# A change to a kernel

A Trainium2 kernel in raw Bass. Each change is traced through the code before it is run; then its result is given, and at the end why.

## The inputs

From the reference program:

~~~python
kernel_name = 'mk_decoder_postln_d2_seqx_r4_c6d460'
~~~

The reference program's inputs, by name, type and shape:

~~~text
x: float32 [4, 512, 512]
ctx_1024: float32 [4, 512, 256]
L0_attn_q_w: float32 [512, 512]
L0_attn_q_b: float32 [512]
L0_attn_k_w: float32 [512, 512]
L0_attn_k_b: float32 [512]
L0_attn_v_w: float32 [512, 512]
L0_attn_v_b: float32 [512]
L0_attn_o_w: float32 [512, 512]
L0_attn_o_b: float32 [512]
L0_xattn_in_proj_w: float32 [512, 256]
L0_xattn_conv_w: float32 [512, 1, 4]
L0_xattn_conv_b: float32 [512]
L0_xattn_x_proj_w: float32 [48, 512]
L0_xattn_dt_proj_w: float32 [512, 16]
L0_xattn_dt_proj_b: float32 [512]
L0_xattn_A_log: float32 [512, 16]
L0_xattn_D: float32 [512]
L0_ffn_w_fc: float32 [1280, 512]
L0_ffn_w_proj: float32 [512, 1280]
L1_attn_weight_qkv: float32 [768, 512]
L1_attn_weight_proj: float32 [512, 512]
L1_xattn_Wq: float32 [512, 2048]
L1_xattn_Wk: float32 [256, 2048]
L1_xattn_Wv: float32 [256, 2048]
L1_xattn_Wo: float32 [2048, 512]
L1_xattn_gq: float32 [128]
L1_xattn_gk: float32 [128]
L1_ffn_lut: float32 [16]
L1_ffn_gate_idx: int32 [1376, 512]
L1_ffn_up_idx: int32 [1376, 512]
L1_ffn_down_idx: int32 [512, 1376]
~~~

## The kernel

This version passes the check below. Parts that the changes do not touch are left out, as marked.

~~~python
from contextlib import ExitStack
import numpy as np
import concourse.bass as bass
from concourse import mybir
F32 = mybir.dt.float32
F32R = mybir.dt.float32r
I32 = mybir.dt.int32
U32 = mybir.dt.uint32
ALU = mybir.AluOpType
ACT = mybir.ActivationFunctionType
AX = mybir.AxisListType
P = 128
B, S, D = 4, 512, 512
KD = D // P
NT = S // P
# ... lines 16 to 26 left out
XH, XD = 16, 128
XI = XH * XD
F1 = 1376
KF1 = (F1 + P - 1) // P
FR1 = F1 - (KF1 - 1) * P
LUT = 16
NIDX = 3 * D * F1
# ... lines 34 to 40 stand in the diff
HR = 6
SBUF_END = 229344
LN_EPS = 1e-5
START = 1
STORED0 = 16
def after(c, per, k):
    return c * per + k
# ... lines 48 to 59 left out
def build(nc, io, stages=5):
# ... lines 61 to 64 left out
    wkv_dram = nc.dram_tensor("wkv_dram", [XH // 4, 2, P, 2 * KC * 4 * XD], F32).ap()
    kept = [nc.dram_tensor(f"x{n}_dram", [B, S, D], F32).ap() for n in range(1, 6)]
    with ExitStack() as ctx:
# ... lines 68 to 71 left out
        bank = [ctx.enter_context(nc.psum_tensor(f"bank{i}", [P, 512], F32)) for i in range(8)]
        sb = Space(nc, 16512)
        ident = sb("ident", [P, P])
        ones = sb("ones", [P, P])
        blockmask = sb("blockmask", [P, P])
        hmask = sb("hmask", [P, 4, H0])
        hexp = sb("hexp", [H0, D])
        xc = sb("xc", [P, 2, NT, D])
        xT_at = sb.at
        xT = sb("xT", [P, KD, S])
        xo = sb("xo", [P, NT, D])
        rsum = sb("rsum", [P, 2, D])
        st6 = sb("st6", [P, 2, 8])
        mv = sb("mv", [P, 2, 2])
        rstd = sb("rstd", [P, 2, 4])
        mhalf = sb("mhalf", [P, 16])
        shared_end = sb.at
        consts_in = sem("consts_in")
        passed = sem("passed")
        ones_set = sem("ones_set")
        x_loaded = [sem("x_loaded0"), sem("x_loaded1")]
        ln_sum = sem("ln_sum")
        ln_stats = sem("ln_stats")
        ln_moments = sem("ln_moments")
        ln_eps = sem("ln_eps")
        ln_rstd = sem("ln_rstd")
        ln_shift = sem("ln_shift")
        ln_out = sem("ln_out")
# ... lines 100 to 102 left out
        v_full = sem("v_full")
# ... lines 104 to 199 left out
        PER_A = [0, 4 + KF0, 16, len(TILES4) // B, 4 + KF1]
        RING = [2, 4, 4, 3, 4]
        PER_V = [0, 4, 4, 4 * XH + 4, KF1 + 4]
        PER_T = [8, 4, 4, 4, 4]
        A0, V0, T0 = ([sum(per[:n]) * B for n in range(6)] for per in (PER_A, PER_V, PER_T))
# ... lines 205 to 208 left out
        def hold(eng):
            eng.sem_inc(passed, 1)
        def ln_first(dve, T, k, free, psum, x, scalar=None):
# ... lines 212 to 222 left out
        def ln_pool(pool, T, k):
            pool.wait_ge(ln_moments, START + T + 1)
            hold(pool)
            pool.tensor_scalar(rstd[:, k, 1:2], mv[:, k, 1:2], LN_EPS, None, ALU.add).then_inc(ln_eps, 1)
            pool.wait_ge(ln_eps, START + T + 1)
            pool.tensor_tensor(rstd[:, k, 0:1], rstd[:, k, 1:2], mhalf[:, 0:1], ALU.pow).then_inc(ln_rstd, 1)
# ... lines 229 to 251 left out
        A = s1("A", [P, KI, NST])
# ... lines 253 to 321 left out
        s4 = Space(nc, shared_end)
        oT = s4("oT", [P, XH, S]); woh = s4("woh", [P, 2, D])
        oT_end = s4.at
        s5w = Space(nc, oT_end)
        v4 = s4("v4", [P, 2, NT, 4 * XD])
        kt4 = s4("kt4", [P, NT, 4 * XD])
        q_hi = s4("q_hi", [P, S], F32R); q_lo = s4("q_lo", [P, S], F32R)
        k_hi = s4("k_hi", [P, S], F32R); k_lo = s4("k_lo", [P, S], F32R)
        rq = s4("rq", [P, 2, 2, 4]); kss = s4("kss", [P, NT, 4])
        o_hi3 = Space(nc, s4.at)("o_hi3", [P, 2, S], F32R); o_lo3 = Space(nc, s4.at + 2 * 4 * S)("o_lo3", [P, 2, S], F32R)
# ... lines 332 to 338 stand in the diff
        ctx4 = s4("ctx4", [P, KC, S]); g2 = s4("g2", [P, 4]); lut = s4("lut_sb", [P, LUT])
        ctx_hi = s4("ctx_hi", [P, KC, S], F32R); ctx_lo = s4("ctx_lo", [P, KC, S], F32R)
        wxq = s4("wxq", [P, 2, KD, P])
        wxk = s4("wxk", [P, KC, 4 * XD]); wxk_s = s4("wxk_s", [P, 2, KC, 4 * XD], F32R)
        wxv = s4("wxv", [P, KC, 4 * XD]); wxv_s = s4("wxv_s", [P, 2, KC, 4 * XD], F32R)
        s3w = Space(nc, s4.at)
        wqkv = s3w("wqkv", [P, KD, QKV]); wpr = s3w("wpr", [P, KD, D])
        sq = s4("sq", [P, S]); kr = s4("kr", [P, S])
        x_hi3 = Space(nc, xT_at)("x_hi3", [P, KD, S], F32R); x_lo3 = s4("x_lo3", [P, KD, S], F32R)
        wxq_s = s4("wxq_s", [P, 2, 2, KD, P], F32R)
# ... lines 349 to 358 left out
        GROUPS = XH // 4
# ... lines 360 to 362 left out
        k_sum = sem("k_sum"); k_mean = sem("k_mean"); k_pow = sem("k_pow"); k_scaled = sem("k_scaled")
# ... lines 364 to 376 left out
        lut_step = sem("lut_step"); w_out = [sem("w_out0"), sem("w_out1")]; h5_ready = sem("h5_ready")
# ... lines 378 to 394 left out
        def _(sp):
# ... lines 396 to 470 left out
            if stages >= 4:
# ... lines 472 to 506 left out
                def back_wxkv(c, g):
                    if g:
                        sp.wait_ge(a_done, max(evicted4(c, "v", g - 1, 3), evicted4(c, "k", g - 1, 3)))
                    else:
                        sp.wait_ge(a_done, evicted4(c - 1, "k", GROUPS - 1, 3))
                    sp.wait_ge(wxv_stored, START + 16 * GROUPS)
                    sp.dma_start(wxv_s[:, :, :, :].rearrange("p e k n -> p (e k n)").bitcast(F32), wkv_dram[g, 0, :, :]).then_inc(wxv_back, 16)
                    sp.wait_ge(wxk_stored, START + 16 * GROUPS)
# ... lines 515 to 523 left out
                def load_idx(n):
                    if n >= 2:
                        sp.wait_ge(lut_step, START + 19 * (n - 1))
                    sp.dma_start(idx[:, n % 2, :], io["idx"][bass.ds(n, 1), :, :].rearrange("a p n -> p (a n)")).then_inc(idx_in[n % 2], 16)
                def store_unit(n):
                    sp.wait_ge(lut_step, START + 19 * (n + 1))
                    sp.dma_start(w_dram.rearrange("(u p n) -> u p n", p=P, n=UL)[bass.ds(n, 1), :, :]
                                 .rearrange("a p n -> p (a n)"), val[:, 4 * (n % 2), :]).then_inc(w_out[n % 2], 16)
# ... lines 532 to 536 left out
                for c in range(B):
                    for p in (c % 2,):
                        if c == 0:
                            sp.wait_ge(stored, STORED0 + 32 * B + 16 * (B - 1))
                            sp.wait_ge(ln_sum, START + T0[3] - 2 * 4)
                            sp.dma_start(xc[:, 0, 0:NT - 1, :], rows_of(kept[2], 0)[:, 0:NT - 1, :]).then_inc(x_first, 16)
                            sp.wait_ge(stored, STORED0 + 48 * B)
                            sp.dma_start(xc[:, 0, NT - 1:NT, :], rows_of(kept[2], 0)[:, NT - 1:NT, :]).then_inc(x_loaded[0], 16)
                            load_wxk(1)
                            load_wxv(1)
                        for hh in range(XH):
                            g, n = hh // 4, FIRST[c] + sum(LUTS[c][:hh // 4])
                            if hh % 4 == 0:
                                load_idx(n)
                                if g and LUTS[c][g - 1] == 2:
# ... lines 552 to 558 stand in the diff
                                    store_wxq(0)
                                    store_wxkv(0)
                                if hh + 1 < XH:
# ... lines 562 to 564 left out
                                if hh % 4 == 3 and hh // 4 + 1 < GROUPS:
                                    store_wxkv(hh // 4 + 1)
                                if hh % 4 == 3 and hh // 4 + 2 < GROUPS:
# ... lines 568 to 579 left out
                                back_wxkv(c + 1, 0)
                        if c == B - 1 and stages >= 5:
                            load_chunk(4, 0, 0, rows_of)
# ... lines 583 to 595 stand in the diff
            if stages >= 5:
                for c in range(1, B):
                    load_chunk(4, c, c % 2, rows_of)
            sp.wait_ge(stored, STORED0 + 16 * B * stages)
        @block.tensor
        def _(pe):
# ... lines 602 to 876 left out
            if stages >= 4:
# ... lines 878 to 898 left out
                def keys(c, g, tiles):
                    pe.wait_ge(ctx_split, START + c + 1)
                    if c:
                        pe.wait_ge(wxk_back, START + 16 * after(c - 1, GROUPS, g + 1))
# ... lines 903 to 909 left out
                def values(c, g):
                    pe.wait_ge(ctx_split, START + c + 1)
                    if c:
                        pe.wait_ge(wxv_back, START + 16 * after(c - 1, GROUPS, g + 1))
# ... lines 914 to 920 left out
                def turn_x(c, ks):
                    if c:
                        pe.wait_ge(x_loaded[c % 2], START + x_count(3, c // 2))
                    else:
                        pe.wait_ge(x_first, START + 32)
                        pe.wait_ge(ln_out, START + T0[2] + 4 * (B - 1) + 1)
                    for k in ks:
                        d = bank4(c, "x", k)
                        for t in range(NT):
                            x = xc[:, c % 2, t, :] if c or t < NT - 1 else xo[:, 0, :]
                            m = pe.transpose(d[:, t * P:(t + 1) * P], x[:, k * P:(k + 1) * P], ident[:, :])
                        m.then_inc(a_full, 1)
                def queries(c, hh):
# ... lines 934 to 939 left out
                    pe.wait_ge(x3_split, START + after(c, KD, KD))
                    d = bank4(c, "q", hh)
                    three4(d[:, :], [p for k in range(KD) for p in (
# ... lines 943 to 949 stand in the diff
                    m.then_inc(a_full, 1)
                def query_squares(c, hh):
                    ready4(c, "q", hh)
# ... lines 953 to 956 left out
                def scores(c, hh):
                    pe.wait_ge(q_split, START + after(c, XH, hh + 1))
                    pe.wait_ge(k_split, START + after(c, XH, hh + 1))
                    for t in range(NT):
                        if c and hh == 0:
                            pe.wait_ge(ln_sum, START + T0[3] + after(c - 1, 4, t + 1))
# ... lines 963 to 976 left out
                def out_rounded(c, hh):
                    pe.wait_ge(o_split, START + after(c, XH, hh + 1))
                    for t in range(NT):
# ... lines 980 to 983 left out
                        if hh == XH - 1:
                            m.then_inc(v_full, 1)
# ... lines 986 to 1094 left out
        def _(act):
# ... lines 1096 to 1176 left out
            for c in range(B):
                more = c + 1 < B
                for U in range(NU):
# ... lines 1180 to 1182 left out
                    for n in range(2):
                        G = 2 * (c * NU + U) + n
                        act.wait_ge(scanned, START + max(0, G - 1))
                        act.activation(bank[2 + n][:, :], dt[:, c % 2, et, :], ACT.Exp,
                                       scale=A[:, et, 2 * w + n:2 * w + n + 1]).then_inc(dA_ready, 1)
# ... lines 1188 to 1276 left out
            if stages >= 3:
# ... lines 1278 to 1295 left out
                def exps(c, b):
                    s = sce[:, b * H0:(b + 1) * H0, 0:b + 1]
                    act.wait_ge(sm_sub, START + after(c, B, b + 1))
                    act.activation(s, s, ACT.Exp, scale=float(HD) ** -0.5).then_inc(sm_exp, 1)
# ... lines 1300 to 1311 left out
                for c in range(B):
# ... lines 1313 to 1317 left out
                    if c == B - 1 and stages >= 4:
                        act.wait_ge(ctx4_loaded, START + 16)
                        act.activation(ctx_hi[:, :, :], ctx4[:, :, :], ACT.Copy).then_inc(ctx_rounded, 1)
                        act.wait_ge(wxk_loaded, START + 16)
                        act.activation(wxk_hi, wxk[:, :, :], ACT.Copy).then_inc(wxk_rounded, 1)
                        act.wait_ge(wxv_loaded, START + 16)
                        act.activation(wxv_hi, wxv[:, :, :], ACT.Copy).then_inc(wxv_rounded, 1)
# ... lines 1325 to 1336 left out
            if stages >= 4:
                act.wait_ge(stage_loaded[3], START + L0[3])
                for c in range(B):
                    for p in (c % 2,):
                        def got(*name):
# ... lines 1342 to 1350 stand in the diff
                        def x_rounded3(c, ks):
                            for k in ks:
                                bring(x_hi3[:, k, :], got(c, "x", k))
# ... lines 1354 to 1357 left out
                        def turned_keys(c, hh):
                            act.wait_ge(g2_ready, START + 1)
                            act.wait_ge(k_split, START + after(c, XH, hh))
                            bring(kr[:, :], got(c, "kT", hh), scale=g2[:, 2:3])
                            act.wait_ge(a_done, evicted4(c, "kT", hh))
                            act.activation(k_hi[:, :], kr[:, :], ACT.Copy).then_inc(k_rounded, 1)
                        def exps(hh):
                            for t in range(NT):
                                act.wait_ge(nmax_ready, START + after(c, 4 * XH, 4 * hh + t + 1))
                                act.activation(p4[:, t, :], bank[4 + t][:, :], ACT.Exp, bias=sm4[:, 4 + t:5 + t],
                                               scale=rq[:, hh % 2, 1, t:t + 1], accum_out=sm4[:, 8 + t:9 + t]).then_inc(p_exp, 1)
                        def round_wxq(n):
# ... lines 1370 to 1372 left out
                            act.activation(wxq_hi[:, n % 2, :, :], wxq[:, n % 2, :, :], ACT.Copy).then_inc(wxq_rounded, 1)
                        def round_wxk(n):
                            act.wait_ge(wxk_loaded, START + 16 * (n + 1))
                            act.wait_ge(wxk_stored, START + 16 * n)
                            act.activation(wxk_hi, wxk[:, :, :], ACT.Copy).then_inc(wxk_rounded, 1)
                        def round_wxv(n):
                            act.wait_ge(wxv_loaded, START + 16 * (n + 1))
                            act.wait_ge(wxv_stored, START + 16 * n)
                            act.activation(wxv_hi, wxv[:, :, :], ACT.Copy).then_inc(wxv_rounded, 1)
                        def round_ctx(n):
                            act.wait_ge(ctx4_loaded, START + 16 * (n + 1))
                            act.activation(ctx_hi[:, :, :], ctx4[:, :, :], ACT.Copy).then_inc(ctx_rounded, 1)
                        def round_out(hh):
# ... lines 1386 to 1389 left out
                            act.activation(o_hi3[:, hh % 2, :], oT[:, hh, :], ACT.Copy)
                            if hh == 0:
                                act.wait_ge(a_full, evicted4(c, "o", XH - 1))
                            act.activation(w_hi3[:, hh % 2, :], woh[:, hh % 2, :], ACT.Copy).then_inc(o_rounded, 1)
                        if c == 0:
                            act.wait_ge(v_full, START + V0[3])
                            round_wxq(0)
                            round_wxq(1)
                            keys(0, 0, range(NT))
                            values(0, 0)
                            x_rounded3(0, range(KD))
# ... lines 1401 to 1406 stand in the diff
                            if hh:
                                bring(oT[:, hh - 1, :], got(c, "o", hh - 1))
                            if c == 0 and hh + 2 < XH:
                                round_wxq(hh + 2)
                            if c == 0 and hh % 4 == 0 and hh // 4 + 1 < GROUPS:
                                round_wxv(hh // 4 + 1)
                            if c == 0 and hh % 4 == 1 and hh // 4 + 1 < GROUPS:
# ... lines 1414 to 1443 left out
                            values(c + 1, 0)
            if stages >= 5:
                act.wait_ge(a_done, START + A0[4])
# ... lines 1447 to 1453 stand in the diff
                    n, k = slices[j]
                    act.dma_start((wg, wu)[n][:, k, :], wd[n, :].rearrange("(k p n) -> p k n", p=P, n=F1)[:, k, :])\
                        .then_inc(slice_in[j % 2], 16)
# ... lines 1457 to 1463 left out
                for j, (n, k) in enumerate(slices):
# ... lines 1465 to 1467 left out
                    act.activation((wg_hi, wu_hi)[n][:, k, :], (wg, wu)[n][:, k, :], ACT.Copy).then_inc(w_rounded, 1)
# ... lines 1469 to 1472 left out
                for c in range(B):
                    for f, f0, fw in tiles(F1):
# ... lines 1475 to 1477 left out
                        if c == 0:
# ... lines 1479 to 1481 left out
                            act.activation(wdn_hi[0:fw, f, :], wdn[0:fw, f, :], ACT.Copy).then_inc(down_rounded, 1)
# ... lines 1483 to 1487 left out
                        elif c:
                            act.wait_ge(v_full, START + V0[4] + after(c, PER_V[4], 0))
                        act.activation(h5_hi[0:fw, f % HR5, :], h5[0:fw, f % 2, :], ACT.Copy).then_inc(h5_rounded, 1)
# ... lines 1491 to 1493 left out
        def _(dve):
            def norms(n, c, psum_of, x_of, dst_of, k0, v0, scalar=None, between=()):
                def first(t):
                    dve.wait_ge(v_full, START + V0[n] + after(c, PER_V[n], v0 + t + 1))
                    ln_first(dve, T0[n] + after(c, PER_T[n], k0 + t), t % 2, T0[n] + after(c, PER_T[n], max(0, k0 + t - 1)), psum_of(t), x_of(t), scalar)
                def last(t):
                    ln_last(dve, T0[n] + after(c, PER_T[n], k0 + t), t % 2, dst_of(t))
                first(0)
                for step in between:
                    step()
                for t in range(1, NT):
                    first(t)
                    last(t - 1)
                last(NT - 1)
# ... lines 1508 to 1532 left out
            def minus_rest(c, m):
                two = slice(2 * m, 2 * m + 2)
                dve.wait_ge(sp_p, START + after(c, 2, m + 1))
                dve.scalar_tensor_tensor(e_t[:, two, :], one_e[:, two, :], -1.0, e_t[:, two, :], ALU.add, ALU.subtract).then_inc(sp_s, 1)
            def logs_rest(c):
                dve.wait_ge(sp_l, START + c + 1)
                for m in range(2):
                    two = slice(2 * m, 2 * m + 2)
                    dve.tensor_tensor(e_t[:, two, :], one_e[:, two, :], e_t[:, two, :], ALU.subtract).then_inc(sp_a, 1)
            def add_relu(c):
                for m in range(2):
                    two = slice(2 * m, 2 * m + 2)
# ... lines 1545 to 1696 left out
            if stages >= 3:
                dve.wait_ge(stage_loaded[2], START + L0[2])
                for c in range(B):
                    for p in (c % 2,):
# ... lines 1701 to 1770 left out
                        elif stages >= 4:
                            dve.wait_ge(ctx_rounded, START + 1)
                            dve.tensor_tensor(ctx_lo[:, :, :], ctx4[:, :, :], ctx_hi[:, :, :], ALU.subtract).then_inc(ctx_split, 1)
                            dve.wait_ge(wxk_rounded, START + 1)
                            dve.tensor_tensor(wxk_lo, wxk[:, :, :], wxk_hi, ALU.subtract).then_inc(wxk_split, 1)
                            dve.wait_ge(wxv_rounded, START + 1)
                            dve.tensor_tensor(wxv_lo, wxv[:, :, :], wxv_hi, ALU.subtract).then_inc(wxv_split, 1)
                        first(3)
                        last(3)
            if stages >= 4:
                dve.wait_ge(stage_loaded[3], START + L0[3])
                dve.tensor_tensor(g2[:, 2:3], g2[:, 0:1], g2[:, 1:2], ALU.mult).then_inc(g2_ready, 1)
# ... lines 1783 to 1786 left out
                dve.wait_ge(lx_ready, START + 2)
                def masks(n):
                    r = n % 2
# ... lines 1790 to 1797 stand in the diff
                    dve.tensor_scalar(val[:, s, :].bitcast(U32), msk[:, 0, :].bitcast(U32), lx[:, j:j + 1], le[:, j:j + 1],
                                      ALU.bitwise_and, ALU.bitwise_xor).then_inc(lut_step, 1)
                def choose(s, m, other, n, done):
                    dve.wait_ge(lut_step, START + 19 * n + done)
                    hold(dve)
                    dve.copy_predicated(val[:, s, :], m, val[:, other, :]).then_inc(lut_step, 1)
                def first_pair(n):
                    s = 4 * (n % 2)
                    dve.wait_ge(w_out[n % 2], START + 16 * (n // 2))
                    dve.wait_ge(lut_step, START + 19 * n + 4)
                    entry(0, s)
                    entry(1, 1)
                    choose(s, msk[:, 1, :], 1, n, 6)
                def second_pair(n):
                    s = 4 * (n % 2)
                    entry(2, 2)
                    entry(3, 3)
                    choose(2, msk[:, 1, :], 3, n, 9)
                    choose(s, msk[:, 2, :], 2, n, 10)
                def third_pair(n):
                    dve.wait_ge(lut_step, START + 19 * n + 11)
                    entry(4, 1)
                    entry(5, 2)
                    choose(1, msk[:, 1, :], 2, n, 13)
                def fourth_pair(n):
                    s = 4 * (n % 2)
                    dve.wait_ge(lut_step, START + 19 * n + 14)
                    entry(6, 2)
                    entry(7, 3)
                    choose(2, msk[:, 1, :], 3, n, 16)
                    choose(1, msk[:, 2, :], 2, n, 17)
                    choose(s, idx[:, n % 2, :], 1, n, 18)
                def split_weights():
                    for k in range(KD):
                        dve.wait_ge(w_rounded, START + k + 1)
                        dve.tensor_tensor(wg_lo[:, k, :], wg[:, k, :], wg_hi[:, k, :], ALU.subtract).then_inc(gate_split, 1)
                    for k in range(KD):
                        dve.wait_ge(w_rounded, START + KD + k + 1)
                        dve.tensor_tensor(wu_lo[:, k, :], wu[:, k, :], wu_hi[:, k, :], ALU.subtract).then_inc(up_split, 1)
                def y_rest(c):
                    for k in range(KD):
                        dve.wait_ge(a_done, START + A0[4] + after(c, PER_A[4], k + 1))
                        dve.tensor_tensor(y_lo[:, k, :], bank[k][:, :], y_hi[:, k, :], ALU.subtract).then_inc(y_split, 1)
                for c in range(B):
                    for p in (c % 2,):
                        def key_norms(c, g, tiles):
# ... lines 1844 to 1850 stand in the diff
                                    dve.wait_ge(k_sum, START + max(0, m - 7))
                                    dve.scalar_tensor_tensor(rsum[:, m // 4 % 2, n * XD:(n + 1) * XD], v, 1.0 / XD, v, ALU.mult, ALU.mult,
                                                             accum_out=kss[:, t, n:n + 1]).then_inc(k_sum, 1)
# ... lines 1854 to 1862 stand in the diff
                            dve.tensor_scalar(rq[:, hh % 2, 0, :], bank[3][:, 0:4], 1.0 / XD, LN_EPS, ALU.mult, ALU.add).then_inc(rq_raw, 1)
                        def q_rest(c, hh):
                            dve.wait_ge(a_done, evicted4(c, "q", hh))
                            dve.tensor_tensor(q_lo[:, :], bank[TILES4[c, "q", hh] % 3][:, :], q_hi[:, :], ALU.subtract).then_inc(q_split, 1)
                        def k_rest(c, hh):
                            dve.wait_ge(k_rounded, START + after(c, XH, hh + 1))
                            dve.tensor_tensor(k_lo[:, :], kr[:, :], k_hi[:, :], ALU.subtract).then_inc(k_split, 1)
                        def wxq_rest(n):
                            dve.wait_ge(wxq_rounded, START + n + 1)
                            dve.tensor_tensor(wxq_lo[:, n % 2, :, :], wxq[:, n % 2, :, :], wxq_hi[:, n % 2, :, :], ALU.subtract).then_inc(wxq_split, 1)
                        def wxk_rest(n):
                            dve.wait_ge(wxk_rounded, START + n + 1)
                            dve.tensor_tensor(wxk_lo, wxk[:, :, :], wxk_hi, ALU.subtract).then_inc(wxk_split, 1)
                        def wxv_rest(n):
                            dve.wait_ge(wxv_rounded, START + n + 1)
                            dve.tensor_tensor(wxv_lo, wxv[:, :, :], wxv_hi, ALU.subtract).then_inc(wxv_split, 1)
                        def ctx_rest(n):
                            dve.wait_ge(ctx_rounded, START + n + 1)
                            dve.tensor_tensor(ctx_lo[:, :, :], ctx4[:, :, :], ctx_hi[:, :, :], ALU.subtract).then_inc(ctx_split, 1)
                        def x3_rest(c, ks):
                            for k in ks:
                                dve.wait_ge(a_done, evicted4(c, "x", k))
                                dve.tensor_tensor(x_lo3[:, k, :], bank[TILES4[c, "x", k] % 3][:, :], x_hi3[:, k, :], ALU.subtract).then_inc(x3_split, 1)
                        def out_rest(hh):
                            dve.wait_ge(o_rounded, START + after(c, XH, hh + 1))
                            dve.tensor_tensor(o_lo3[:, hh % 2, :], oT[:, hh, :], o_hi3[:, hh % 2, :], ALU.subtract)
                            dve.tensor_tensor(w_lo3[:, hh % 2, :], woh[:, hh % 2, :], w_hi3[:, hh % 2, :], ALU.subtract).then_inc(o_split, 1)
# ... lines 1890 to 1898 left out
                        for hh in range(XH):
                            for t in (0, 2):
                                n = 4 * hh + t
                                for e in range(2):
                                    dve.wait_ge(v_full, START + V0[3] + after(c, PER_V[3], n + e + 1))
                                    dve.tensor_reduce(sm4[:, t + e:t + e + 1], bank[4 + t + e][:, :], AX.X, ALU.max).then_inc(max_ready, 1)
# ... lines 1905 to 1907 left out
                                dve.scalar_tensor_tensor(sm4[:, 4 + t:6 + t], sm4[:, t:t + 2], -1.0, rq[:, hh % 2, 1, t:t + 2],
                                                         ALU.mult, ALU.mult).then_inc(nmax_ready, 2)
                            if hh % 4 == 3 and hh < XH - 1:
                                key_scale(c, hh // 4 + 1)
                            for t in (0, 2):
                                n = 4 * hh + t
                                dve.wait_ge(p_exp, START + after(c, 4 * XH, n + 2))
                                dve.reciprocal(sm4[:, 12 + t:14 + t], sm4[:, 8 + t:10 + t]).then_inc(rs_ready, 2)
                                dve.wait_ge(rs_ready, START + after(c, 4 * XH, n + 2))
                                for e in range(2):
                                    dve.tensor_scalar(p4[:, t + e, :], p4[:, t + e, :], sm4[:, 12 + t + e:13 + t + e], None, ALU.mult)\
                                        .then_inc(p_ready, 1)
                            g, n, two = hh // 4, FIRST[c] + sum(LUTS[c][:hh // 4]), LUTS[c][hh // 4] == 2
# ... lines 1921 to 1927 left out
                            if c == 0 and hh % 4 == 0 and hh // 4 + 1 < GROUPS:
                                wxv_rest(hh // 4 + 1)
                            if c == 0 and hh % 4 == 1 and hh // 4 + 1 < GROUPS:
# ... lines 1931 to 2000 stand in the diff
                        for f, f0, fw in tiles(F1):
                            dve.wait_ge(a_done, START + A0[4] + after(c, PER_A[4], 4 + f + 1))
                            dve.wait_ge(v_full, START + V0[4] + after(c, PER_V[4], f + 1))
                            dve.tensor_tensor(h5[0:fw, f % 2, :], bank[2 + f % 2][0:fw, :], sg[0:fw, f % 2, :], ALU.mult).then_inc(h5_ready, 1)
                            if c == 0:
                                dve.wait_ge(down_rounded, START + f + 1)
                                dve.tensor_tensor(wdn_lo[0:fw, f, :], wdn[0:fw, f, :], wdn_hi[0:fw, f, :], ALU.subtract)\
                                    .then_inc(down_split, 1)
                            dve.wait_ge(h5_rounded, START + after(c, KF1, f + 1))
                            dve.tensor_tensor(h5_lo[0:fw, f % HR5, :], h5[0:fw, f % 2, :], h5_hi[0:fw, f % HR5, :], ALU.subtract)\
# ... lines 2011 to 2014 left out
                        norms(4, c, lambda t: bank[4 + t][:, :], lambda t: xc[:, p, t, :], lambda t: xo[:, t, :], 0, KF1)
        @block.gpsimd
        def _(pool):
            def store_chunk(n, c):
                view = places_of if n == 2 else rows_of
                pool.wait_ge(ln_out, START + T0[n] + after(c, PER_T[n], PER_T[n]))
                pool.dma_start(view(kept[n] if n + 1 < stages else out, c), xo[:, :, :]).then_inc(stored, 16)
# ... lines 2022 to 2026 left out
            def inputs(c, et):
# ... lines 2028 to 2031 left out
                pool.tensor_tensor(du[:, et, :], dt[:, c % 2, et, :], u[:, et, :], ALU.mult).then_inc(du_ready, 1)
            def input_of(c, U):
# ... lines 2034 to 2041 left out
                pool.tensor_tensor(h[:, G % HR, :, :], du[:, et:et + 1, :].to_broadcast([P, 2, S]),
                                   Bb[:, w % 2, :, :], ALU.mult).then_inc(dBu_ready, 1)
# ... lines 2044 to 2072 left out
            def values_of(c, b):
                for a in range(1, b + 1):
# ... lines 2075 to 2077 left out
                    pool.tensor_tensor(pv[:, m % 2, :, :, :], weight(b, a),
                                       part(c, a, (QPK + 1) * HD, 1).to_broadcast([P, KVH, QPK, HD]), ALU.mult).then_inc(pv_ready, 1)
# ... lines 2080 to 2100 left out
            def key_rms(c, g):
                for t in range(NT):
                    pool.wait_ge(k_sum, START + 4 * after(c, 16, 4 * g + t + 1))
                    hold(pool)
                    pool.tensor_scalar(kss[:, t, :], kss[:, t, :], LN_EPS, None, ALU.add).then_inc(k_mean, 1)
                    pool.wait_ge(k_mean, START + after(c, 16, 4 * g + t + 1))
                    pool.tensor_tensor(kss[:, t, :], kss[:, t, :], mhalf[:, 0:4], ALU.pow).then_inc(k_pow, 1)
            def query_rms(c, hh):
                r = rq[:, hh % 2]
                pool.wait_ge(rq_raw, START + after(c, XH, hh + 1))
                pool.tensor_tensor(r[:, 0, :], r[:, 0, :], mhalf[:, 0:4], ALU.pow).then_inc(rq_one, 1)
                pool.wait_ge(rq_one, START + after(c, XH, hh + 1))
                hold(pool)
                pool.tensor_scalar(r[:, 1, :], r[:, 0, :], float(XD) ** -0.5, None, ALU.mult).then_inc(rq_pow, 1)
            def cross(c):
                if c == 0:
# ... lines 2117 to 2122 stand in the diff
                        key_rms(c, hh // 4 + 1)
                if c + 1 < B:
# ... lines 2125 to 2132 stand in the diff
                        attention(c)
                    continue
                if n == 3:
# ... lines 2136 to 2138 left out
                with pool.Fori(0, B // 2) as i:
                    for p in range(2):
                        c = 2 * i + p
                        for t in range(NT):
                            ln_pool(pool, T0[n] + after(c, PER_T[n], t), t % 2)
                        store_chunk(n, c)
# ... lines 2145 to 2177 left out
~~~

## The check

Each version is built for the chip and then run in the instruction-level simulator with its race detector on. The run must end, and the outputs must be finite and agree with the reference within bounds. A version can fail by a data race, a semaphore race, a deadlock, NaN or inf, wrong values, a read of memory that it has not written, or a refusal by the build. The simulator fills memory that was never written with NaN and refuses most reads of bytes that still belong to an earlier tile.

## Change 1, to the kernel above

~~~diff
--- before.py
+++ after.py
@@ -34,7 +34,7 @@
 UNITS = B * XH // 2
 UL = NIDX // UNITS // P
 HR5 = 3
-LUTS = ((2, 1, 2, 1), (2, 2, 2, 2), (2, 2, 2, 1), (2, 2, 2, 2))
+LUTS = ((1, 1, 1, 2), (2, 2, 2, 2), (2, 2, 2, 2), (2, 2, 2, 2))
 LATE = (1, 1, 1, 0)
 FIRST = [sum(sum(g) for g in LUTS[:c]) + sum(LATE[:c]) for c in range(B + 1)]
 DN = ((0, 4), (4, 8), (8, KF1 - 1), (KF1 - 1, KF1))
@@ -332,7 +332,8 @@
         p4 = s4("p4", [P, NT, S])
         w_hi3 = Space(nc, s4.at)("w_hi3", [P, 2, D], F32R); w_lo3 = Space(nc, s4.at + 2 * 4 * D)("w_lo3", [P, 2, D], F32R)
         pT = s4("pT", [P, NT, S])
-        sm4 = s4("sm4", [P, 16])
+        sm4 = s4("sm4", [P, 16]); st4 = s4("st4", [P, NT, 8]); mv4 = s4("mv4", [P, NT, 2]); rstd4 = s4("rstd4", [P, NT, 4])
+        SHIFT3 = 8 * B - 4
         lx = s4("lx", [P, LUT // 2], U32); le = s4("le", [P, LUT // 2], U32)
         idx = s4("idx", [P, 2, UL], I32); msk = s4("msk", [P, 3, UL], I32); val = s4("val", [P, 5, UL])
         early_at = s4.at
@@ -552,7 +553,7 @@
                                     store_unit(n - 1)
                                 if LUTS[c][g] == 2:
                                     load_idx(n + 1)
-                            if hh % 4 == 2:
+                            if hh % 4 == (2 if c and hh < XH - 4 else 3):
                                 store_unit(n)
                             if c == 0:
                                 if hh == 0:
@@ -583,13 +584,13 @@
                         n = FIRST[c] + sum(LUTS[c])
                         for hh in range(2):
                             load_wo(c, hh)
-                        if LUTS[c][3] == 2:
+                        if c == B - 1:
                             store_unit(n - 1)
                         for m in range(n, FIRST[c + 1]):
                             load_idx(m)
                         for hh in range(2, XH):
-                            if hh == 11 and n + 1 < FIRST[c + 1]:
-                                store_unit(n)
+                            if hh == 8 and c < B - 1:
+                                store_unit(n - 1)
                             load_wo(c, hh)
                         if n < FIRST[c + 1]:
                             store_unit(FIRST[c + 1] - 1)
@@ -943,7 +944,7 @@
                         (wxq_hi[:, hh % 2, k, :], x_hi3[:, k, :]), (wxq_lo[:, hh % 2, k, :], x_hi3[:, k, :]),
                         (wxq_hi[:, hh % 2, k, :], x_lo3[:, k, :]))], a_full)
                 def turn_keys(c, hh):
-                    pe.wait_ge(k_scaled, START + after(c, 16, 4 * (hh // 4) + 4))
+                    pe.wait_ge(k_scaled, START + after(c, 4 * XH, 4 * hh + 4))
                     d = bank4(c, "kT", hh)
                     for t in range(NT):
                         m = pe.transpose(d[:, t * P:(t + 1) * P], kt4[:, t, (hh % 4) * P:(hh % 4 + 1) * P], ident[:, :])
@@ -1342,9 +1343,17 @@
                             act.wait_ge(a_full, evicted4(*name))
                             return bank[TILES4[name] % 3][:, :]
                         def keys(c, g, tiles):
-                            act.wait_ge(k_scaled, START + after(c, 16, 4 * g))
+                            act.wait_ge(k_scaled, START + after(c, 4 * XH, 16 * g))
                             for t in tiles:
                                 bring(kt4[:, t, :], got(c, "k", g, t))
+                        def key_scale(c, hh):
+                            act.wait_ge(k_scaled, START + after(c, 4 * XH, 4 * hh))
+                            for t in range(NT):
+                                v = kt4[:, t, (hh % 4) * XD:(hh % 4 + 1) * XD]
+                                act.activation(v, v, ACT.Copy, scale=kss[:, t, hh % 4:hh % 4 + 1]).then_inc(k_scaled, 1)
+                        def last3(c, t):
+                            act.wait_ge(ln_shift, START + SHIFT3 + after(c, NT, t + 1))
+                            act.activation(xo[:, t, :], xo[:, t, :], ACT.Identity, scale=rstd4[:, t, 0:1], bias=rstd4[:, t, 2:3]).then_inc(ln_out, 1)
                         def values(c, g):
                             for t in range(NT):
                                 bring(v4[:, g % 2, t, :], got(c, "v", g, t))
@@ -1401,6 +1410,10 @@
                             queries(0, 0)
                             turned_keys(0, 0)
                         for hh in range(XH):
+                            if c and 1 <= hh <= NT:
+                                last3(c - 1, hh - 1)
+                            if hh % 4 != 3:
+                                key_scale(c, hh + 1)
                             exps(hh)
                             if hh + 1 < XH:
                                 queries(c, hh + 1)
@@ -1447,7 +1460,7 @@
                 for n in range(2):
                     act.wait_ge(w_out[n], START + 16 * UNITS // 2)
                 act.wait_ge(p_ready, START + B * 4 * XH)
-                act.wait_ge(k_scaled, START + B * 16)
+                act.wait_ge(k_scaled, START + B * 4 * XH)
                 wd = w_dram.rearrange("(m n) -> m n", m=3)
                 slices = [(n, k) for n in range(2) for k in range(KD)]
                 def load_slice(j):
@@ -1790,8 +1803,10 @@
                     dve.wait_ge(idx_in[r], START + 16 * (n // 2 + 1))
                     dve.wait_ge(lut_step, START + 19 * n)
                     dve.tensor_scalar(msk[:, 0, :], idx[:, r, :], 31, 31, ALU.logical_shift_left, ALU.arith_shift_right).then_inc(lut_step, 1)
-                    for b in (1, 2):
-                        dve.tensor_scalar(msk[:, b, :], idx[:, r, :], 1 << b, None, ALU.bitwise_and).then_inc(lut_step, 1)
+                    dve.tensor_scalar(msk[:, 1, :], idx[:, r, :], 2, None, ALU.bitwise_and).then_inc(lut_step, 1)
+                def masks_rest(n):
+                    r = n % 2
+                    dve.tensor_scalar(msk[:, 2, :], idx[:, r, :], 4, None, ALU.bitwise_and).then_inc(lut_step, 1)
                     dve.wait_ge(lut_step, START + 19 * n + 3)
                     dve.tensor_scalar(idx[:, r, :], idx[:, r, :], 8, None, ALU.bitwise_and).then_inc(lut_step, 1)
                 def entry(j, s):
@@ -1844,7 +1859,7 @@
                             for t in tiles:
                                 dve.wait_ge(a_done, evicted4(c, "k", g, t))
                                 dve.wait_ge(k_mean, START + after(c, 16, max(0, 4 * g + t - 3)))
-                                dve.wait_ge(ln_out, START + T0[3] + after(c if g else max(0, c - 1), 4, 0))
+                                dve.wait_ge(ln_out, START + T0[3])
                                 for n in range(4):
                                     m = after(c, 4 * 16, 16 * g + 4 * t + n)
                                     v = kt4[:, t, n * XD:(n + 1) * XD]
@@ -1854,9 +1869,8 @@
                         def key_scale(c, g):
                             for t in range(NT):
                                 dve.wait_ge(k_pow, START + after(c, 16, 4 * g + t + 1))
-                                v = kt4[:, t, :].rearrange("p (n d) -> p n d", d=XD)
-                                dve.tensor_tensor(v, v, kss[:, t, :].rearrange("p (n a) -> p n a", a=1).to_broadcast([P, 4, XD]),
-                                                  ALU.mult).then_inc(k_scaled, 1)
+                                v = kt4[:, t, 0:XD]
+                                dve.tensor_scalar(v, v, kss[:, t, 0:1], None, ALU.mult).then_inc(k_scaled, 1)
                         def query_mean(c, hh):
                             dve.wait_ge(rq_full, START + after(c, XH, hh + 1))
                             dve.wait_ge(p_exp, START + after(c, 4 * XH, max(0, 4 * hh - 4)))
@@ -1931,70 +1945,103 @@
                                 wxk_rest(hh // 4 + 1)
                             if hh % 4 == 0:
                                 masks(n)
-                                first_pair(n)
-                            if g < GROUPS - 1:
+                                masks_rest(n)
+                            if g == GROUPS - 1:
+                                if hh % 4 == 0:
+                                    first_pair(n)
+                                if hh % 4 == 1:
+                                    second_pair(n)
+                                if hh % 4 == 2:
+                                    third_pair(n)
+                                if hh % 4 == 3:
+                                    fourth_pair(n)
+                                    masks(n + 1)
+                                    masks_rest(n + 1)
+                                    first_pair(n + 1)
+                                if hh % 4 == 3 and c == B - 1:
+                                    second_pair(n + 1)
+                                    third_pair(n + 1)
+                                    fourth_pair(n + 1)
+                            elif two:
+                                if hh % 4 == 0:
+                                    first_pair(n)
                                 if hh % 4 == 1:
                                     second_pair(n)
                                     third_pair(n)
                                     fourth_pair(n)
-                                if hh % 4 == 1 and two:
                                     masks(n + 1)
-                                if hh % 4 == 2 and two:
+                                if hh % 4 == 2:
+                                    masks_rest(n + 1)
                                     first_pair(n + 1)
                                     second_pair(n + 1)
                                     third_pair(n + 1)
-                                if hh % 4 == 3 and two:
+                                if hh % 4 == 3:
                                     fourth_pair(n + 1)
                             else:
                                 if hh % 4 == 1:
+                                    first_pair(n)
                                     second_pair(n)
                                     third_pair(n)
                                 if hh % 4 == 2:
                                     fourth_pair(n)
-                                if hh % 4 == 2 and two:
-                                    masks(n + 1)
-                                if hh % 4 == 3 and two:
-                                    first_pair(n + 1)
-                                    second_pair(n + 1)
-                                    third_pair(n + 1)
-                                    fourth_pair(n + 1)
                             if hh % 4 == 2 and hh // 4 < 3:
                                 key_norms(c, hh // 4 + 1, range(NT))
-                            if hh == 12 and c + 1 < B:
+                            if hh == 13 and c + 1 < B:
                                 ctx_rest(c + 1)
                         if c < B - 1:
                             n = FIRST[c] + sum(LUTS[c])
                             for hh in range(XH):
                                 out_rest(hh)
+                                if hh == 0:
+                                    second_pair(n - 1)
                                 if hh == 1:
                                     x3_rest(c + 1, (0, 1))
                                 if hh == 2:
                                     x3_rest(c + 1, (2, 3))
-                                if 3 <= hh < 7:
-                                    key_norms(c + 1, 0, (hh - 3,))
-                                if hh == 7:
+                                if hh == 3:
+                                    third_pair(n - 1)
+                                if hh == 5:
+                                    fourth_pair(n - 1)
+                                if 4 <= hh < 8:
+                                    key_norms(c + 1, 0, (hh - 4,))
+                                if hh == 8:
                                     masks(n)
-                                if hh == 8:
+                                    masks_rest(n)
+                                if hh == 9:
                                     key_scale(c + 1, 0)
-                                if hh == 9:
+                                if hh == 10:
                                     first_pair(n)
-                                if hh == 10:
-                                    second_pair(n)
                                 if hh == 11:
                                     q_rest(c + 1, 0)
                                 if hh == 12:
-                                    third_pair(n)
+                                    second_pair(n)
                                 if hh == 13:
                                     k_rest(c + 1, 0)
                                     query_mean(c + 1, 0)
                                 if hh == 14:
+                                    third_pair(n)
+                                if hh == 15:
                                     fourth_pair(n)
                         if c == B - 1 and stages >= 5:
                             split_weights()
                             dve.wait_ge(v_full, START + V0[4])
                             y_rest(0)
                         dve.wait_ge(stored, STORED0 + 48 * B + 16 * c)
-                        norms(3, c, lambda t: bank[4 + t][:, :], lambda t: xc[:, p, t, :], lambda t: xo[:, t, :], 0, 4 * XH)
+                        T = T0[3] + after(c, PER_T[3], 0)
+                        for t in range(NT):
+                            dve.wait_ge(v_full, START + V0[3] + after(c, PER_V[3], 4 * XH + t + 1))
+                            dve.tensor_tensor(xo[:, t, :], bank[4 + t][:, :], xc[:, p, t, :], ALU.add).then_inc(ln_sum, 1)
+                        for t in range(NT):
+                            dve.wait_ge(ln_sum, START + T + t + 1)
+                            dve.bn_stats(st4[:, t, 0:6], xo[:, t, :]).then_inc(ln_stats, 1)
+                            dve.wait_ge(ln_stats, START + T + t + 1)
+                            hold(dve)
+                            dve.bn_aggr(mv4[:, t, :], st4[:, t, 0:6]).then_inc(ln_moments, 1)
+                        if c == B - 1:
+                            for t in range(NT):
+                                dve.wait_ge(ln_rstd, START + T + t + 1)
+                                dve.tensor_scalar(xo[:, t, :], xo[:, t, :], mv4[:, t, 0:1], rstd4[:, t, 0:1],
+                                                  ALU.subtract, ALU.mult).then_inc(ln_out, 1)
             if stages >= 5:
                 for c in range(B):
                     for p in (c % 2,):
@@ -2117,6 +2164,8 @@
                     key_rms(0, 0)
                     query_rms(0, 0)
                 for hh in range(XH):
+                    if hh == NT + 1 and c:
+                        store_chunk(3, c - 1)
                     if hh:
                         query_rms(c, hh)
                     if hh % 4 == 3 and hh < XH - 1:
@@ -2125,8 +2174,18 @@
                     key_rms(c + 1, 0)
                     query_rms(c + 1, 0)
                 for t in range(NT):
-                    ln_pool(pool, T0[3] + after(c, PER_T[3], t), t % 2)
-                store_chunk(3, c)
+                    T = T0[3] + after(c, PER_T[3], t)
+                    pool.wait_ge(ln_moments, START + T + 1)
+                    hold(pool)
+                    pool.tensor_scalar(rstd4[:, t, 1:2], mv4[:, t, 1:2], LN_EPS, None, ALU.add).then_inc(ln_eps, 1)
+                    pool.wait_ge(ln_eps, START + T + 1)
+                    pool.tensor_tensor(rstd4[:, t, 0:1], rstd4[:, t, 1:2], mhalf[:, 0:1], ALU.pow).then_inc(ln_rstd, 1)
+                    if c + 1 < B:
+                        pool.wait_ge(ln_rstd, START + T + 1)
+                        hold(pool)
+                        pool.tensor_scalar(rstd4[:, t, 2:3], mv4[:, t, 0:1], rstd4[:, t, 0:1], -1.0, ALU.mult, ALU.mult).then_inc(ln_shift, 1)
+                if c == B - 1:
+                    store_chunk(3, c)
             for n in range(1, min(stages, 5)):
                 if n == 2:
                     for c in range(B):
~~~

### Trace

1. Hunks in order.
 - `LUTS` changes, so `FIRST` changes.
 - `st4`, `mv4`, `rstd4` are allocated after `sm4`, and `SHIFT3` = 28.
 - SP moves `store_unit` in the head loop and in the tail.
 - PE `turn_keys` waits `k_scaled` per head.
 - ACT gains `key_scale` (on `kt4`, `kss`) and `last3` (on `xo`, `rstd4`).
 - The ACT stage-5 wait becomes `B * 4 * XH`.
 - DVE: `masks` is split; the `key_norms` wait on `ln_out` is fixed at `T0[3]`; `key_scale` covers one head; units and tail are rescheduled; the last norm is rewritten on `xo`, `st4`, `mv4`.
 - Pool: `store_chunk(3, c - 1)` comes late, and `rstd4` with `ln_shift` is new.

2. Unit numbers. Sums are 5, 8, 8, 8 with `LATE` 1, 1, 1, 0, so `FIRST` = 0, 6, 15, 24, 32. UNITS = 4*16/2 = 32. Closed.

3. Does each unit still make 19 steps in the order its waits assume? `masks` gives 1, 2; `masks_rest` 3, 4; the pairs end at 7, 11, 14, 19. The wait `19 * n + 3` stands before the fourth step. In a two-unit group `masks(n + 1)` follows `fourth_pair(n)` and waits 19(n+1). In the last group unit n runs over hh 12 to 15, and n+1 starts at 15. For c<3, `second_pair(n - 1)`, third and fourth follow at tail heads 0, 3, 5, before `masks(n)` at 8. The counts hold.

4. Do SP stores and loads deadlock with that? For c=0, groups 0 to 2, the unit ends at DVE hh%4==2 and is stored at 3. For c>=1, `fourth_pair(n)` is at 1 and the store at 2; n+1 is stored at the next group's start. In group 3, `store_unit(n)` at hh 15 waits for DVE hh 15. The tail store at hh 8 waits for DVE tail head 5. `load_idx(n)` in the tail needs unit n-2, done at hh 15. For c=3, n=32 and unit 31 is stored after two `load_wo`. The SP lines between are partly left out; no cycle shows in the printed ones.

5. `k_scaled` has two incrementers. Per group DVE gives 4 and ACT 3*4, so 16 per group and 64 per c, as the new waits use. Head 1: ACT waits 4, DVE's head 0. Head 5: ACT waits 20. Can DVE's group g+1 increments overtake ACT's head 4g+3? DVE waits `k_pow`, fed by `k_sum`, fed by `a_done` of `keys(c, g+1)`, and that ACT call first waits `after(c, 4 * XH, 16 * g)` of the new group. The increments are ordered, and the same chain protects `kss` and `kt4`. The last trip, hh=15, skips `key_scale`.

6. Is `key_norms` safe on `rsum` without the later `ln_out` wait? The stage-4 norm no longer passes through `ln_first`; the new adds write `xo`, so the `T0[3]` wait covers the earlier stage. Closed.

7. `xo` and the deferred norm. For c=0: adds, then `bn_stats` behind `ln_sum`, then `bn_aggr`, Pool power, `ln_shift`; ACT at c=1, heads 1 to 4 waits 28+1 to 28+4; Pool stores before `query_rms(1, 5)`. The next adds wait `STORED0 + 48 * B + 16 * c`. ACT reaches head 4 with `query_rms` through 4 already done, so Pool's wait does not starve it. The base of 28 rests on left-out increments and is not judged. `ln_out` gains 12 from ACT and 4 from DVE.

8. Operands. `st4` [P,4,8] holds six statistics, `mv4` two, `rstd4` three; all are SBUF, and Pool touches no PSUM. `Identity` with pointer scale and bias matches what the Trainium skill's page on ScalarE activation LUTs allows.

9. Are the new buffers' bytes free for as long as they live? For c=3 they are used last of all: after `split_weights()` and `y_rest(0)`, DVE runs `dve.bn_stats(st4[:, t, 0:6], ...)` and `bn_aggr(mv4...)`, and Pool writes `rstd4`. Yet `s5w = Space(nc, oT_end)` puts stage-5 weights over the s4 area that begins at `v4`.

10. The offset of `st4` from `oT_end`: `v4` 16384, `kt4` 8192, four q/k halves 8192, `rq` 64, `kss` 64, `p4` 8192, `pT` 8192, `sm4` 64. That is 49344, assuming no padding; the new buffers take 128 + 32 + 64 = 224 bytes there.

11. What does stage 5 keep at 49344? `wg` and `wu` are [P, 4, 1376] fp32 by their use, 22016 bytes each, 44032 together. `wg_hi`, `wu_hi`, `wg_lo`, `wu_lo` are each as large, 132096 in all if none alias. `shared_end` is about 57 KiB in bytes thousands (16512 plus `xc` 16384, `xT` and `xo` 8192 each, `rsum` 4096 and small ones), so `oT_end` is about 94000 and `SBUF_END` leaves about 135000. The six arrays nearly fill it. Even if `lo` overlaid its source, four arrays of 88064 from `oT_end` would cover 49344. The allocating lines are left out, so the exact tensor is not seen; a hole at that place is hardly possible.

12. Correction to the wording of step 11: `shared_end` is about 57 thousand bytes, not KiB. The conclusion is unchanged.

13. Could the weights move into `oT`'s area instead? `split_weights()` runs before `dve.wait_ge(v_full, START + V0[4])`, while the out projection still reads `oT`. The `oT` and `woh` bytes, 36864, would also hold `y_lo`, `sg`, `h5`, `h5_hi`, `h5_lo` (8192 + 4096 + 4096 + 12288). So the weights lie past `oT_end`.

14. Do the stage-5 waits protect the overlay? ACT waits `a_done`, `w_out`, `p_ready` and `k_scaled` before loading and rounding weights. These end the uses of `p4`, `sm4`, `kt4` and the units, which sufficed for old residents. None speaks of `mv4`, `rstd4` or `st4`, whose c=3 use comes later. The previous norm used `st6`, `mv`, `rstd` in the shared area.

15. The consequence. DVE writes `st4`/`mv4` and Pool writes `rstd4` over bytes that hold split weights. PE's stage-5 products can begin from `gate_split`, `up_split` and `y_split`, all raised before those writes, and read the same bytes. In the printed lines nothing orders PE's reads against Pool's `rstd4` writes. Besides the race, 224 bytes of weights per partition would be damaged, giving wrong values.

16. Weighing. The schedule, the counts and the deferred norm close in the printed lines. The fault is the placement of `st4`, `mv4`, `rstd4`. An unordered overlap should be reported before outputs are compared, so a data race ranks above wrong values. The doubt is the unseen allocation. Forecast: a race on the overlaid bytes during the last chunk.

Verdict before the run: it fails with a data race (chance of passing: 27 in 100).

### Result

The version failed with a data race.

~~~text
RaceCondition: Single-core race (core 0)
WRITE(st4_137) without proper synchronization with prior op WRITE(wdn_167) that updates down_loaded0 to 17, but this WRITE only waited on down_loaded0 >= 0. The prior op is SDMA packets on HWDGE queue of Activation (qActDynamicHW) engines 0,1,2,3,4,5,6,7,8,9,10,11,12,13,14,15 (#12 on engine 0).
Prior Instruction I-16841 : ACT DMACopy out=[dt.float32@wdn_167_set:[[5632, 128], [512, 4], [1, 512]]] in=[dt.float32@w_dram_set+1409024:[[512, 128], [65536, 4], [1, 512]]] queue=qActDynamicHW mode=Copy oob_is_err=True cce_op=AluOpType.bypass single_packet=False ant_dge_precooked=True  update:S[down_loaded0]+=16
Current Instruction I-24163 : DVE BNStats wait:S[ln_sum]>=78 out=[dt.float32@st4_137_set:[[32, 128], [1, 6]]] in=[dt.float32@xo_56_set:[[2048, 128], [1, 512]]]  update:S[ln_stats]++1
~~~

## Trying a fix

Steps 9 and 14 found it. The message ties `st4_137` to the `wdn_167` load: DVE I-24163 waits for `ln_sum` 78, not for `down_loaded0` 17. A repair must keep all three statistics buffers below `oT_end`; placing them after `woh` leaves stages 1 to 3's base alone.

~~~diff
--- before.py
+++ after.py
@@ -322,4 +322,5 @@
         s4 = Space(nc, shared_end)
         oT = s4("oT", [P, XH, S]); woh = s4("woh", [P, 2, D])
+        st4 = s4("st4", [P, NT, 8]); mv4 = s4("mv4", [P, NT, 2]); rstd4 = s4("rstd4", [P, NT, 4])
         oT_end = s4.at
         s5w = Space(nc, oT_end)
@@ -333,5 +334,5 @@
         w_hi3 = Space(nc, s4.at)("w_hi3", [P, 2, D], F32R); w_lo3 = Space(nc, s4.at + 2 * 4 * D)("w_lo3", [P, 2, D], F32R)
         pT = s4("pT", [P, NT, S])
-        sm4 = s4("sm4", [P, 16]); st4 = s4("st4", [P, NT, 8]); mv4 = s4("mv4", [P, NT, 2]); rstd4 = s4("rstd4", [P, NT, 4])
+        sm4 = s4("sm4", [P, 16])
         SHIFT3 = 8 * B - 4
         lx = s4("lx", [P, LUT // 2], U32); le = s4("le", [P, LUT // 2], U32)
~~~

`s5w` now starts above all three buffers, and its offset to `v4` through `val` is again that of the passing version. The stage-4 total stays; the stage-5 weights end 224 bytes higher, which likely fits under `SBUF_END`. The stage-5 activations likely fit in the 36864 bytes of `oT` and `woh`, so they stop short of `st4`. A left-out size, or the base 28 of `SHIFT3`, could still fail; passing is likelier. Chance of passing: 80 in 100.

The patched version passed the check.

The run confirms that the moved layout builds, fits and clears the race; it was not run on a chip. The patch cures the overlap, adds no order and gives up no part of the change, only 224 bytes of stage-5 room. "A repair must keep" the buffers below `oT_end` is too strong: a wait before the overlapping loads would also order the writes. Placed on ACT ahead of the `w_rounded` increments, though, such a wait would deadlock, since DVE's `split_weights()` waits for them before it reaches the statistics. The two space claims marked "likely" rested on left-out lines. So did the claim about the base of stages 1 to 3: of their spaces only `s3w` is printed, and it starts where change 1 put it, 224 bytes above its place in the first kernel.

## Why change 1 failed

The rule is the message's: two writes to the same bytes need an order between them. Before the change the last chunk's statistics needed none against the stage-5 loads, since `st6`, `mv` and `rstd` lie below `shared_end`.

A chip could be harmed, depending on when the DMA lands. By the code, DVE computes `wdn_lo` after `bn_stats`, so a landed weight is replaced by statistics. A later landing spoils `st4` if `bn_aggr` has not yet read it (not run).

The trace in hindsight. The forecast was right. Steps 9 and 14 decided it.

Step 15 is false: "over bytes that hold split weights" should read `wdn`, the unsplit down weights. The reported pair is the ACT queue's DMA write against DVE's `bn_stats` write, where the step had PE's reads against Pool's `rstd4` write. Its clause that PE's products "read the same bytes" is not borne out either: under `st4` the message names `wdn`, not a gate or up array.

Step 11 lists six gate and up arrays and omits `wdn`, 5632 * 4 = 22528 bytes. With it the sum is 154624, more than the 135000 that the step allows, so "The six arrays nearly fill it" cannot hold with all seven apart in that space. It rested on left-out allocation lines. Step 13's placement was also inferred.

The byte sums 49344, 224, 36864 and 132096 recount. Step 15's "224 bytes of weights per partition would be damaged" is too high: 224 is the allocation, and at c = 3 the code writes 96 bytes of `st4` (`0:6`), 32 of `mv4` and 32 of `rstd4` (columns 0 and 1), which is 160. The result settles the doubt whether a stage-5 tensor covers `st4`. The damaged weights, named as a second fault, have the same cause and are gone in the patched version.

To carry over. When a buffer is placed in space that a later tensor overlays, check that its last use is ordered before the first write of that tensor, which may be a load issued early.
